# A change to a kernel

A Trainium2 kernel in raw Bass. Each change is traced through the code before it is run; then its result is given, and at the end why.

## The inputs

From the reference program:

~~~python
kernel_name = 'mk_gnn_resnorm_d2_gnn_r64_9df5e3'
~~~

The reference program's inputs, by name, type and shape:

~~~text
x: float32 [100000, 64]
src: int32 [25000]
dst: int32 [25000]
edge_attr_16: float32 [25000, 16]
edge_attr_3: float32 [25000, 3]
L0_gnn_W: float32 [64, 256]
L0_gnn_W_edge: float32 [16, 256]
L0_gnn_att_src: float32 [4, 64]
L0_gnn_att_dst: float32 [4, 64]
L0_gnn_att_edge: float32 [4, 64]
L0_gnn_bias: float32 [256]
L0_gnn_Wp: float32 [256, 64]
L0_gnn_bp: float32 [64]
L0_gnn_gamma: float32 [64]
L0_gnn_beta: float32 [64]
L1_gnn_Wd1: float32 [3, 64]
L1_gnn_bd1: float32 [64]
L1_gnn_g1: float32 [64]
L1_gnn_b1: float32 [64]
L1_gnn_Wd2: float32 [64, 64]
L1_gnn_bd2: float32 [64]
L1_gnn_g2: float32 [64]
L1_gnn_b2: float32 [64]
L1_gnn_W1: float32 [64, 64]
L1_gnn_W2: float32 [64, 64]
L1_gnn_W3: float32 [64, 64]
~~~

## The kernel

This version passes the check below. Parts that the changes do not touch are left out, as marked.

~~~python
import concourse.bass as bass
from concourse import mybir
from contextlib import ExitStack
N, E, F, H = 100000, 25000, 64, 4
# ... lines 5 to 10 stand in the diff
UNITS = 50
TILES = 4 * UNITS
EP = UNITS * COLS
QR = TILES // 2
PAIRS = UNITS // 2
CH = 12
ALU = mybir.AluOpType
ACT = mybir.ActivationFunctionType
AX = mybir.AxisListType
fp32, bf16, i32 = mybir.dt.float32, mybir.dt.bfloat16, mybir.dt.int32
# ... lines 21 to 34 left out
class Unit:
    def __init__(self, i, off):
        self.i, self.off = i, off
    def back(self, n):
        return Unit(self.i, self.off - n)
    def count(self, n=1):
        return self.i * 4 + (self.off + n)
    def halves(self, n=0):
# ... lines 43 to 65 stand in the diff
MAGIC = float(0x5F1FFFF9)
def root_step(nc, dve, k, v, w, ta, tb, step, before, made):
    c1, c2 = 0.703952253, 0.703952253 * 2.38924456
    if k > 1:
        dve.wait_ge(step, (ROOT_STEPS - 1) * before + (k - 1))
    if k == 1:
        nc.vector.tensor_scalar(ta.bitcast(i32), v.bitcast(i32), 1, None, ALU.arith_shift_right).then_inc(step, 1)
    if k == 2:
        nc.vector.tensor_scalar(tb.bitcast(i32), ta.bitcast(i32), -1.0, MAGIC, ALU.mult, ALU.add).then_inc(step, 1)
    if k == 3:
        nc.vector.scalar_tensor_tensor(ta, tb, -c1, tb, ALU.mult, ALU.mult).then_inc(step, 1)
    if k == 4:
        nc.vector.tensor_tensor(ta, ta, v, ALU.mult).then_inc(step, 1)
    if k == 5:
        nc.vector.scalar_tensor_tensor(tb, ta, c2, tb, ALU.add, ALU.mult).then_inc(step, 1)
    if k == 6:
        nc.vector.scalar_tensor_tensor(ta, tb, -0.5, tb, ALU.mult, ALU.mult).then_inc(step, 1)
    if k == 7:
        nc.vector.tensor_tensor(ta, ta, v, ALU.mult).then_inc(step, 1)
    if k == 8:
        nc.vector.scalar_tensor_tensor(w, ta, 1.5, tb, ALU.add, ALU.mult).then_inc(made, 1)
ROOT_STEPS = 8
def slots(eng, total, skew, body, ahead=0):
# ... lines 89 to 96 left out
def gnn(nc, x, gidx, drow, dblk, eaT, ea3, p64, p128, out):
    x1 = nc.dram_tensor("x1_table", [N, F], fp32, kind="Internal").ap()
    logit_rows = nc.dram_tensor("logit_rows", [CH, EP], fp32, kind="Internal").ap()
# ... lines 100 to 102 left out
    with ExitStack() as ctx:
        def sb(name, shape, dt=fp32):
            return ctx.enter_context(nc.sbuf_tensor(name, shape, dt))
        def sem(name):
            return ctx.enter_context(nc.semaphore(name))
        def places(ph, phase):
            def buffer(name, shape, dt=fp32):
                return ph.enter_context(nc.sbuf_tensor(f"{phase}_{name}", shape, dt))
# ... lines 111 to 117 stand in the diff
        XT = sb("XT", [128, EP])
        def c64(n):
            return prm64[:, P64[n][0]:P64[n][1]]
        def c128(n):
            return prm[:, P128[n][0]:P128[n][1]]
        ident, Cm = c128("ident"), c128("C")
# ... lines 124 to 130 stand in the diff
        CG = sb("CG", [128, 128])
        Wd1 = sb("Wd1", [7, 128])
        b2row = sb("b2row", [1, 128])
# ... lines 134 to 141 left out
        s_prm, s_pe0, s_ev0, s_pe1, s_z0, s_gix = (sem(n) for n in (
            "params_loaded", "products_made", "products_copied", "beta_projected", "zeroed", "indices_loaded"))
        with nc.Block() as block:
            @block.sync
            def _(sp):
                sp.dma_start(prm64[:, :], p64).then_inc(s_prm, 16)
                sp.dma_start(prm[:, :], p128).then_inc(s_prm, 16)
                sp.dma_start(gix[:, :], gidx).then_inc(s_gix, 16)
                sp.wait_ge(s_gix, 16)
            @block.tensor
            def _(pe):
# ... lines 153 to 163 left out
                    nc.tensor.matmul(bank[4][:, 0:1], Wp[:, h, :], c64("bias")[:, h:h + 1],
                                     start=(h == 0), stop=(h == H - 1))
                nc.tensor.matmul(bank[5][:, 0:1], Cm, c128("beta"), start=True, stop=True)
                nc.tensor.matmul(bank[0][0:1, 256:384], c128("bd2"), Cm, start=True, stop=True)
# ... lines 168 to 179 stand in the diff
                for s in range(2):
                    nc.vector.tensor_copy(headsel[32 * s:32 * s + 24, :, :],
                                          c128("head")[0:24, :].rearrange("r (h m) -> r h m", h=H))
# ... lines 183 to 185 left out
                nc.vector.tensor_copy(Mblk[64:128, 64:128], bank[1][64:128, 0:F])
                nc.vector.tensor_copy(Wal[0:64, 0:4], bank[2][0:64, 0:4])
                nc.vector.tensor_copy(Wal[64:128, 0:4], bank[2][64:128, 4:8])
# ... lines 189 to 196 stand in the diff
                nc.vector.tensor_scalar(CG[:, :], Cm, c128("gamma"), None, ALU.mult)
                nc.vector.memset(ones[:, :], 1.0)
                nc.vector.tensor_copy(Wd1[:, :], bank[6][0:7, 0:128])
                nc.vector.tensor_copy(Wd2[:, :], bank[7][:, 0:128])
                nc.vector.tensor_scalar(c128("Wqq")[0:64, :], c128("Wqq")[0:64, :], -1.0, None, ALU.mult).then_inc(s_ev0, 1)
                for k in range(3):
                    src = b2row if k % 2 == 0 else b2rest
                    if k == 0:
                        nc.vector.tensor_copy(b2row[:, :], bank[0][0:1, 256:384]).then_inc(s_b2, 1)
# ... lines 206 to 212 left out
                        nc.vector.tensor_tensor(left[:, :], src[:, :], b2part[:, :], ALU.subtract).then_inc(s_b2, 1)
                        dve.wait_ge(s_b2, 2 * k + 3)
# ... lines 215 to 220 stand in the diff
            xT = [sbp(f"xT{i}", [128, COLS]) for i in range(4)]
            ex = [sbp(f"ex{i}", [128, COLS]) for i in range(2)]
# ... lines 223 to 255 stand in the diff
                    t = table[n0:n0 + NODES, :]
# ... lines 257 to 262 stand in the diff
                def load(u):
                    atleast(sp, xt_made, u.count(-3))
                    sp.dma_start(rows[u.off % 4][:, :], node_rows(x, u)).then_inc(x_loaded[u.off % 4], 16)
                def store(u):
                    b = u.off % 2
                    sp.wait_ge(out_made, u.count(1))
                    if u.static() and u.count(0) == DENSE - 1:
# ... lines 270 to 331 stand in the diff
                    pe.wait_ge(x_loaded[u.off % 4], u.quarters(1) * 16)
                    atleast(pe, x_copied, u.count(0))
                    for j in range(4):
                        last = nc.tensor.transpose(pT[:, j * 128:(j + 1) * 128],
                                                   rows[u.off % 4][:, j * 128:(j + 1) * 128], ident)
                    last.then_inc(xt_made, 1)
                def project(u):
# ... lines 339 to 446 stand in the diff
                    atleast(dve, h_made, u.count(0))
# ... lines 448 to 536 stand in the diff
        firsts = sb("firsts", [128, TILES])
        with ExitStack() as ph:
            sbp, semp = places(ph, "weigh")
# ... lines 540 to 562 left out
            ids_loaded, masks_made = semp("ids_loaded"), semp("masks_made")
            loaded, ends_made, turned, chained, back, stepped, weights_done, exps_asked, exps_made, saved = (
                semp(n) for n in ("loaded", "ends_made", "turned", "chained", "back", "stepped", "weights_done",
# ... lines 566 to 589 left out
            def _(pe):
                for n, (c0_, c1_, forward, maxima) in enumerate(ROUNDS):
                    groups = [(c0_, maxima), (maxima, c1_)] if maxima else [(c0_, c1_)]
                    pe.wait_ge(ends_made, n + 1)
                    for g, (a, b) in enumerate(groups):
                        for k in range(2):
                            for h in range(2):
                                last = nc.tensor.transpose(bank[2 * g + k][0:b - a, h * QR:(h + 1) * QR],
                                                           ends[:, k, h, a:b], ident[0:QR, 0:QR])
                    last.then_inc(turned, 1)
                    pe.wait_ge(chained, n + 1)
                    for g, (a, b) in enumerate(groups):
                        for h in range(2):
                            first = h * QR + (0 if forward else 1)
                            last = nc.tensor.transpose(bank[4 + h][0:QR, a:b], chain[0:b - a, g, first:first + QR],
                                                       ident[0:b - a, 0:b - a])
                    last.then_inc(back, 1)
            @block.scalar
            def _(act):
                act.wait_ge(exps_asked, 1)
                nc.scalar.activation(val[:, :, 0:4, :], peak[:, :, :, :], ACT.Exp)
                nc.scalar.activation(loop[:, :, :, :], tmp[:, :, :, :], ACT.Exp).then_inc(exps_made, 1)
            @block.vector
            def _(dve):
# ... lines 614 to 620 left out
                def scans(n, out_, from_, initial):
                    c0_, c1_, forward, maxima = ROUNDS[n]
                    for h in range(2):
                        for c in range(c0_, c1_):
                            o, f = out_[:, h, c, :], from_[:, h, c, :]
                            if forward and c < maxima:
                                last = nc.vector.tensor_tensor_scan(o, drop[:, h, :], f, initial(h, c), ALU.add, ALU.max)
                            elif forward:
                                last = nc.vector.tensor_tensor_scan(o, goes_on[:, h, :], f, initial(h, c), ALU.mult, ALU.add)
# ... lines 630 to 633 left out
                def segment_scan(n, out_, from_):
# ... lines 635 to 644 left out
                    dve.wait_ge(turned, n + 1)
# ... lines 646 to 663 left out
                    last.then_inc(chained, 1)
# ... lines 665 to 718 left out
        with ExitStack() as ph:
            sbp, semp = places(ph, "first")
# ... lines 721 to 736 left out
            w_loaded = [semp(f"w_loaded{i}") for i in range(2)]
            scattered = [semp(f"scattered{i}") for i in range(2)]
            stored = [semp(f"stored{i}") for i in range(2)]
            (spread_made, z_made, z_used, halfway, crossed, summed, xd_copied,
             e_made, g_made, h_made, hc_made, sq_made, var_made, rows_made, v1_made, roots_made, root_steps, scaled,
             yc_made, squared, s_made, v2_made, xr_made, a_staged, b_staged, cleared, flagged) = (semp(n) for n in (
# ... lines 743 to 750 left out
            def _(sp):
                def load(u):
                    b = u.off % 2
                    atleast(sp, summed, u.count(-1))
                    for s in range(2):
                        sp.dma_start(wt[b][32 * s:32 * s + 24, :], weight_rows[:, columns(u, s)]).then_inc(w_loaded[b], 16)
                        sp.dma_start(mask[b][64 * s:64 * s + 64, :],
                                     mask_rows[2:3, columns(u, s)].to_broadcast([64, COLS])).then_inc(w_loaded[b], 16)
# ... lines 759 to 824 left out
                def centre(u):
                    pe.wait_ge(h_made, u.count(1))
                    atleast(pe, sq_made, u.count(0))
                    nc.tensor.matmul(pH[:, :], Cm, hb[:, :], start=True, stop=True).then_inc(hc_made, 1)
# ... lines 829 to 832 left out
                        last = nc.tensor.matmul(pR[:, 2 * j:2 * j + 2], sq[:, j * 128:(j + 1) * 128], c128("ind"),
                                                start=True, stop=True)
                    last.then_inc(var_made, 1)
                def to_rows(u, j):
                    if j == 0:
                        atleast(pe, yc_made, u.count(0))
                    c = slice(j * 128, (j + 1) * 128)
                    nc.tensor.matmul(pG[:, c], hc[:, c], CG[:, :], start=True, stop=True)
                    nc.tensor.matmul(pC[:, c], xd[u.off % 4][:, c], Cm, start=True, stop=True).then_inc(rows_made, 1)
# ... lines 842 to 871 left out
                def square(u):
                    act.wait_ge(hc_made, u.count(1))
                    atleast(act, rows_made, u.count(0) * 4)
                    nc.scalar.activation(sq[:, :], pH[:, :], ACT.Square, bias=ncbeta[:, :])
                    nc.scalar.activation(hc[:, :], pH[:, :], ACT.Identity, bias=ncbeta[:, :]).then_inc(sq_made, 1)
                def square_y(u):
                    act.wait_ge(yc_made, u.count(1))
                    atleast(act, s_made, u.count(0))
                    nc.scalar.activation(q2[:, :, :], yc[u.off % 2][:, :, :], ACT.Square, scale=F ** -0.5).then_inc(squared, 1)
# ... lines 881 to 908 left out
                def elu(u):
                    dve.wait_ge(e_made, u.count(1))
                    atleast(dve, h_made, u.count(0))
                    nc.vector.scalar_tensor_tensor(gb[:, :], ex[:, :], 1.0, rl[:, :], ALU.min, ALU.add).then_inc(g_made, 1)
                def residual(u):
                    atleast(dve, hc_made, u.count(0))
                    dve.wait_ge(g_made, u.count(1))
                    dve.wait_ge(xd_copied, u.count(1))
                    nc.vector.tensor_tensor(hb[:, :], gb[:, :], xd[u.off % 4][:, :], ALU.add).then_inc(h_made, 1)
                def add_eps(u):
                    dve.wait_ge(var_made, u.count(1))
                    atleast(dve, roots_made, u.count(0))
                    nc.vector.tensor_scalar(v[:, 0:8], pR[:, 0:8], EPS, None, ALU.add).then_inc(v1_made, 1)
# ... lines 922 to 943 left out
                def add_scaled(u):
                    dve.wait_ge(scaled, u.count(1))
                    atleast(dve, xr_made, u.count(-1))
                    nc.vector.tensor_tensor(yc[u.off % 2][:, :, :], yb[:, :, :], pC[:, :].rearrange("p (r f) -> p r f", f=F),
                                            ALU.add).then_inc(yc_made, 1)
# ... lines 949 to 1064 left out
                    def square(n, u):
                        act.wait_ge(lin[n], u.count(1))
                        atleast(act, smd[n], u.count(0))
                        nc.scalar.activation(sq[n][:, :, :], pL[n][u.off % 2][:, :].rearrange("p (r f) -> p r f", f=F),
                                             ACT.Square, scale=F ** -0.5).then_inc(sqd[n], 1)
# ... lines 1070 to 1090 left out
                    def sum_squares(n, u):
                        dve.wait_ge(sqd[n], u.count(1))
                        atleast(dve, vmd[n], u.count(0))
                        nc.vector.tensor_reduce(s2[n][:, :], sq[n][:, :, :], AX.X, ALU.add).then_inc(smd[n], 1)
                    def add_eps(n, u):
                        dve.wait_ge(smd[n], u.count(1))
                        atleast(dve, roots_made, u.count(2 * n))
                        nc.vector.tensor_scalar(v[:, 8 * n:8 * n + 8], s2[n][:, :], EPS, None, ALU.add).then_inc(vmd[n], 1)
# ... lines 1099 to 1291 left out
                    def square(u):
                        act.wait_ge(cen_made, u.count(1))
                        atleast(act, s2_made, u.count(0))
                        nc.scalar.activation(sqr[:, :, :], cen[u.off % 2][:, :, :], ACT.Square, scale=F ** -0.5).then_inc(sqr_made, 1)
# ... lines 1296 to 1362 left out
                    def centre(u):
                        dve.wait_ge(nmean_made, u.count(1))
                        atleast(dve, out_made, u.count(-1))
                        nc.vector.tensor_tensor(cen[u.off % 2][:, :, :], res[:, :, :],
                                                nmean[:, :].unsqueeze(2).to_broadcast([128, 4, F]), ALU.add).then_inc(cen_made, 1)
                    def sum_squares(u):
                        dve.wait_ge(sqr_made, u.count(1))
                        nc.vector.tensor_reduce(s2[:, :], sqr[:, :, :], AX.X, ALU.add).then_inc(s2_made, 1)
                    def add_eps(u):
                        dve.wait_ge(s2_made, u.count(1))
                        nc.vector.tensor_scalar(v[:, :], s2[:, :], EPS, None, ALU.add).then_inc(v_made, 1)
                    def root(u, k):
                        if u.valid(UNITS):
                            if k == 1:
                                dve.wait_ge(v_made, u.count(1))
                            root_step(nc, dve, k, v[:, :], w[:, :], ta[:, :], tb[:, :], root_steps, u.count(0), roots_made)
# ... lines 1379 to 1439 left out
    edge = np.array([-1], np.int32)
    before, after = np.concatenate([edge, d[:-1]]), np.concatenate([d[1:], edge])
    dblk = np.stack([blocks(before), blocks(d), blocks(after)], axis=1)
    drow = np.stack([rows(d), rows(after), rows(before)], axis=1)
    eaT = np.concatenate([a["edge_attr_16"].T, np.zeros((16, pad), np.float32)], axis=1)
# ... lines 1445 to 1496 left out
~~~

## The check

Each version is built for the chip and then run in the instruction-level simulator with its race detector on. The run must end, and the outputs must be finite and agree with the reference within bounds. A version can fail by a data race, a semaphore race, a deadlock, NaN or inf, wrong values, a read of memory that it has not written, or a refusal by the build. The simulator fills memory that was never written with NaN and refuses most reads of bytes that still belong to an earlier tile.

## Change 1, to the kernel above

~~~diff
--- before.py
+++ after.py
@@ -5,6 +5,7 @@
 EPS = 1e-5
 BIG = 1.0e30
 SKIP = 8388608.0
+EXP_AND_LN = 6
 COLS = 512
 NODES = 2 * COLS
 DENSE = -(-N // NODES)
@@ -43,23 +44,19 @@
         return self.i * 2 + (self.off // 2 + n)
     def quarters(self, n=0):
         return self.i + (self.off // 4 + n)
-    def edge(self, n):
-        return EdgeUnit(self.i, (self.off - 1) // 2 - n)
+    def edges(self, n=0):
+        return EdgePair(self.i, self.off // 4 - n)
     def static(self):
         return isinstance(self.i, int)
     def valid(self, n):
         return not self.static() or 0 <= self.count(0) < n
-class EdgeUnit:
+class EdgePair:
     def __init__(self, i, off):
         self.i, self.off = i, off
     def count(self, n=1):
-        return self.i * 2 + (self.off + n)
-    def halves(self, n=0):
-        return self.i + (self.off // 2 + n)
-    def next(self):
-        return EdgeUnit(self.i, self.off + 1)
-    def valid(self, n):
-        return not isinstance(self.i, int) or 0 <= self.count(0) < n
+        return self.i + (self.off + n)
+    def valid(self):
+        return not isinstance(self.i, int) or 0 <= self.count(0) < PAIRS
 def atleast(eng, sem, value):
     if not isinstance(value, int) or value > 0:
         eng.wait_ge(sem, value)
@@ -111,7 +108,9 @@
             def semaphore(name):
                 return ph.enter_context(nc.semaphore(f"{phase}_{name}"))
             return buffer, semaphore
-        bank = [ctx.enter_context(nc.psum_tensor(f"bank{i}", [128, COLS], fp32)) for i in range(8)]
+        twin = [ctx.enter_context(nc.psum_tensor(f"twin{i}", [128, 2 * COLS], fp32)) for i in range(2)]
+        bank = [twin[i // 2][:, (i % 2) * COLS:(i % 2 + 1) * COLS] for i in range(4)]
+        bank += [ctx.enter_context(nc.psum_tensor(f"bank{i}", [128, COLS], fp32)) for i in range(4, 8)]
         prm64 = sb("prm64", [64, W64])
         prm = sb("prm", [128, W128])
         gix = sb("gix", [128, UNITS * 8], i32)
@@ -124,7 +123,10 @@
         Mstack = sb("Mstack", [128, H, F])
         Mblk = sb("Mblk", [128, 128])
         Wal = sb("Wal", [128, CH])
-        WalE = sb("WalE", [16, CH])
+        WalE = sb("WalE", [48, CH])
+        AC = sb("AC", [128, 256])
+        nbeta = sb("nbeta", [128, 1])
+        eps1, eps2 = sb("eps1", [128, 1]), sb("eps2", [128, 1])
         c0 = sb("c0", [128, 1])
         c0x = sb("c0x", [128, 1])
         ncbeta = sb("ncbeta", [128, 1])
@@ -168,12 +170,15 @@
                 nc.tensor.matmul(bank[6][0:7, 0:128], c128("Wd1T"), Cm, start=True, stop=True)
                 nc.tensor.matmul(bank[7][:, 0:128], c128("Wd2T"), Cm, start=True, stop=True).then_inc(s_pe0, 1)
                 pe.wait_ge(s_ev0, 2)
-                nc.tensor.matmul(bank[5][:, 3:4], Mblk[:, :], c128("beta"), start=True, stop=True).then_inc(s_pe1, 1)
+                nc.tensor.matmul(bank[5][:, 3:4], Mblk[:, :], c128("beta"), start=True, stop=True)
+                nc.tensor.matmul(bank[1][:, 128:256], Cm, CG[:, :], start=True, stop=True).then_inc(s_pe1, 1)
             @block.vector
             def _(dve):
                 nc.vector.memset(Mblk[:, :], 0.0)
                 nc.vector.memset(b2parts[:, :, :], 0.0)
                 nc.vector.memset(Wal[:, :], 0.0)
+                nc.vector.memset(eps1[:, :], EPS)
+                nc.vector.memset(eps2[:, :], EPS * EPS)
                 nc.vector.memset(WalE[:, :], 0.0).then_inc(s_z0, 1)
                 dve.wait_ge(s_z0, 1)
                 dve.wait_ge(s_prm, 32)
@@ -189,8 +194,11 @@
                 nc.vector.tensor_copy(Wal[64:128, 8:12], bank[2][64:128, 0:4]).then_inc(s_ev0, 1)
                 dve.wait_ge(s_ev0, 1)
                 nc.vector.tensor_tensor(Wal[64:128, 8:12], Wal[64:128, 8:12], bank[2][64:128, 4:8], ALU.add)
-                nc.vector.tensor_copy(WalE[:, 0:4], bank[3][0:16, 0:4])
-                nc.vector.tensor_copy(WalE[:, 4:8], bank[3][0:16, 0:4])
+                for e in range(2):
+                    nc.vector.tensor_copy(WalE[32 * e:32 * e + 16, 0:4], bank[3][0:16, 0:4])
+                    nc.vector.tensor_copy(WalE[32 * e:32 * e + 16, 4:8], bank[3][0:16, 0:4])
+                nc.vector.tensor_copy(AC[:, 128:256], Cm)
+                nc.vector.tensor_scalar(nbeta[:, :], c128("beta"), -1.0, None, ALU.mult)
                 nc.vector.tensor_tensor(c0[:, :], bank[4][:, 0:1], c128("bp"), ALU.add)
                 nc.vector.tensor_scalar(ncbeta[:, :], bank[5][:, 0:1], -1.0, None, ALU.mult)
                 nc.vector.tensor_scalar(minus[:, :], ident, -1.0, None, ALU.mult)
@@ -215,6 +223,7 @@
                 dve.wait_ge(s_ev0, 2)
                 dve.wait_ge(s_pe1, 1)
                 nc.vector.tensor_tensor(c0x[:, :], c0[:, :], bank[5][:, 3:4], ALU.subtract)
+                nc.vector.tensor_copy(AC[:, 0:128], bank[1][:, 128:256])
         with ExitStack() as ph:
             sbp, semp = places(ph, "dense")
             rows = [sbp(f"rows{i}", [128, 8 * F]) for i in range(4)]
@@ -223,33 +232,31 @@
             rl = [sbp(f"rl{i}", [128, COLS]) for i in range(2)]
             gb = sbp("gb", [128, COLS])
             hb = [sbp(f"hb{i}", [128, COLS]) for i in range(2)]
-            sq = [sbp(f"sq{i}", [128, COLS]) for i in range(2)]
-            hc = [sbp(f"hc{i}", [128, COLS]) for i in range(2)]
+            hq = [sbp(f"hq{i}", [128, 8, F]) for i in range(2)]
             yb = sbp("yb", [128, 8, F])
             yc = [sbp(f"yc{i}", [128, 8, F]) for i in range(4)]
             q2 = [sbp(f"q2{i}", [128, 8, F]) for i in range(2)]
-            s2 = sbp("s2", [128, 8])
-            v, w, ta, tb = (sbp(n, [128, 24]) for n in ("v", "w", "ta", "tb"))
+            v = [sbp(f"v{i}", [128, 16]) for i in range(2)]
+            ln = sbp("ln", [128, 24])
+            w = [sbp(f"w{i}", [128, 24]) for i in range(2)]
             xr = [sbp(f"xr{i}", [128, 8, F]) for i in range(2)]
             orow = [sbp(f"orow{i}", [128, 8, F]) for i in range(2)]
-            stage = [sbp(f"stage{i}", [128, 8], i32) for i in range(2)]
             pairs = [sbp(f"pairs{i}", [128, 4, 2 * F]) for i in range(2)]
-            eab = [sbp(f"eab{i}", [16, COLS]) for i in range(2)]
-            lrow = [sbp(f"lrow{i}", [CH, COLS]) for i in range(2)]
-            pT, pH, pR, pA = bank[0], bank[1], bank[2], bank[3]
-            pG, pX, pP = [bank[4], bank[5]], bank[6], bank[7]
+            turned = [sbp(f"turned{i}", [128, COLS]) for i in range(2)]
+            eab = sbp("eab", [48, COLS])
+            lrow = sbp("lrow", [48, COLS])
+            pGC, pT, pP, pX, pA = twin, bank[4], bank[5], bank[6], bank[7]
             x_loaded = [semp(f"x_loaded{i}") for i in range(4)]
             stored = [semp(f"stored{i}") for i in range(2)]
-            (xt_made, x_copied, p_made, e_made, g_made, h_made, hc_made, sq_made, var_made, g_rows_made, v1_made,
-             scaled, y_made, y_squared, y_summed, v2_made, out_made) = (semp(n) for n in (
-                 "xt_made", "x_copied", "p_made", "e_made", "g_made", "h_made", "hc_made", "sq_made", "var_made",
-                 "g_rows_made", "v1_made", "scaled", "y_made", "y_squared", "y_summed", "v2_made", "out_made"))
-            v_cleared, root_steps, roots_made = semp("v_cleared"), semp("root_steps"), semp("roots_made")
+            (xt_made, x_copied, p_made, e_made, g_made, h_made, gc_made, hq_made, v1_made, x_rows_made, scaled, y_made,
+             y_squared, s2_made, lns_made, roots_made, out_made, v_cleared) = (semp(n) for n in (
+                 "xt_made", "x_copied", "p_made", "e_made", "g_made", "h_made", "gc_made", "hq_made", "v1_made",
+                 "x_rows_made", "scaled", "y_made", "y_squared", "s2_made", "lns_made", "roots_made", "out_made",
+                 "v_cleared"))
             gathered = [semp(f"gathered{i}") for i in range(2)]
-            ea_loaded = [semp(f"ea_loaded{i}") for i in range(2)]
-            l_stored = [semp(f"l_stored{i}") for i in range(2)]
-            sources_staged, targets_staged, pair_turned, pair_copied, l_made, l_copied = (semp(n) for n in (
-                "sources_staged", "targets_staged", "pair_turned", "pair_copied", "l_made", "l_copied"))
+            ea_loaded, l_stored, l_made, l_copied = (semp(n) for n in ("ea_loaded", "l_stored", "l_made", "l_copied"))
+            pair_turned, pair_copied, pair_kept = ([semp(f"{n}{i}") for i in range(2)] for n in (
+                "pair_turned", "pair_copied", "pair_kept"))
             def node_rows(table, u):
                 if u.static():
                     n0 = min(u.count(0) * NODES, N - NODES)
@@ -257,6 +264,8 @@
                 else:
                     t = table[bass.ds(u.count(0) * NODES, NODES), :]
                 return t.rearrange("(p r) f -> p (r f)", p=128)
+            def edge_columns(p, k):
+                return bass.ds(p.count(0) * (2 * COLS) + k * COLS, COLS)
             block = ph.enter_context(nc.Block())
             @block.sync
             def _(sp):
@@ -270,62 +279,51 @@
                         sp.wait_ge(stored[1 - b], 32 * ((DENSE - 2) // 2 + 1))
                     sp.dma_start(node_rows(x1, u), xr[b][:, :, :].rearrange("p r f -> p (r f)")).then_inc(stored[b], 16)
                     sp.dma_start(node_rows(out, u), orow[b][:, :, :].rearrange("p r f -> p (r f)")).then_inc(stored[b], 16)
-                def load_attributes(e):
-                    atleast(sp, l_made, e.count(-1))
-                    sp.dma_start(eab[e.off % 2][:, :], eaT[:, bass.ds(e.count(0) * COLS, COLS)])\
-                        .then_inc(ea_loaded[e.off % 2], 16)
-                def store_logits(e):
-                    sp.wait_ge(l_copied, e.count(1))
-                    sp.dma_start(logit_rows[:, bass.ds(e.count(0) * COLS, COLS)], lrow[e.off % 2][:, :])\
-                        .then_inc(l_stored[e.off % 2], 16)
+                def load_attributes(p):
+                    atleast(sp, l_made, p.count(0))
+                    for k in range(2):
+                        sp.dma_start(eab[32 * k:32 * k + 16, :], eaT[:, edge_columns(p, k)]).then_inc(ea_loaded, 16)
+                def keep_pairs(p, k):
+                    sp.wait_ge(pair_copied[k], p.count(1))
+                    sp.dma_start(XT[:, edge_columns(p, k)], turned[k][:, :]).then_inc(pair_kept[k], 16)
+                def store_logits(p):
+                    sp.wait_ge(l_copied, p.count(1))
+                    for k in range(2):
+                        sp.dma_start(logit_rows[:, edge_columns(p, k)], lrow[32 * k:32 * k + CH, :]).then_inc(l_stored, 16)
                 def slot(u):
                     if u.static() and u.count(0) == 0:
                         for ahead in range(3):
                             load(Unit(0, ahead))
                     if u.back(-3).valid(DENSE):
                         load(u.back(-3))
-                    if u.off % 2 == 1:
-                        if u.edge(0).valid(UNITS):
-                            load_attributes(u.edge(0))
-                        if u.edge(2).valid(UNITS):
-                            store_logits(u.edge(2))
-                    if u.back(5).valid(DENSE):
-                        store(u.back(5))
+                    if u.off % 4 == 0 and u.edges(1).valid():
+                        keep_pairs(u.edges(1), 0)
+                    if u.off % 4 == 2 and u.edges(1).valid():
+                        keep_pairs(u.edges(1), 1)
+                    if u.off % 4 == 3 and u.edges(1).valid():
+                        store_logits(u.edges(1))
+                    if u.off % 4 == 3 and u.edges().valid():
+                        load_attributes(u.edges())
+                    if u.back(6).valid(DENSE):
+                        store(u.back(6))
                 slots(sp, DENSE, 6, slot, ahead=4)
                 for b in range(2):
                     sp.wait_ge(stored[b], 32 * (DENSE // 2))
-                    sp.wait_ge(l_stored[b], 16 * (UNITS // 2))
+                for k in range(2):
+                    sp.wait_ge(pair_kept[k], 16 * PAIRS)
+                sp.wait_ge(l_stored, 32 * PAIRS)
             @block.gpsimd
             def _(pool):
-                def stage_sources(e):
-                    if e.valid(UNITS):
-                        atleast(pool, gathered[e.off % 2], e.halves(0) * 128)
-                        nc.gpsimd.tensor_copy(stage[e.off % 2][:, 0:4], gix[:, bass.ds(e.count(0) * 8, 4)])\
-                            .then_inc(sources_staged, 1)
-                def stage_targets(e):
-                    nc.gpsimd.tensor_copy(stage[e.off % 2][:, 4:8], gix[:, bass.ds(e.count(0) * 8 + 4, 4)])\
-                        .then_inc(targets_staged, 1)
-                def gather(e, js):
-                    a = e.off % 2
-                    for j in js:
+                pool.wait_ge(s_gix, 16)
+                for e in range(UNITS):
+                    b = e % 2
+                    if e > 1:
+                        pool.wait_ge(pair_turned[b], e // 2)
+                    for j in range(8):
                         pool.indirect_dma_start(
-                            out=pairs[a][:, j % 4, F * (j // 4):F * (j // 4) + F], out_offset=None, in_=x,
-                            in_offset=bass.IndirectOffsetOnAxis(ap=stage[a][:, j:j + 1], axis=0))\
-                            .then_inc(gathered[a], 16)
-                def edge_unit(e):
-                    atleast(pool, pair_turned, e.count(-1))
-                    pool.wait_ge(sources_staged, e.count(1))
-                    stage_targets(e)
-                    gather(e, range(4))
-                    pool.wait_ge(targets_staged, e.count(1))
-                    stage_sources(e.next())
-                    gather(e, range(4, 8))
-                def slot(u):
-                    if u.static() and u.count(0) == 0:
-                        stage_sources(EdgeUnit(0, 0))
-                    if u.off % 2 == 1 and u.edge(0).valid(UNITS):
-                        edge_unit(u.edge(0))
-                slots(pool, DENSE, 6, slot)
+                            out=pairs[b][:, j % 4, F * (j // 4):F * (j // 4) + F], out_offset=None, in_=x,
+                            in_offset=bass.IndirectOffsetOnAxis(ap=gix[:, 8 * e + j:8 * e + j + 1], axis=0))\
+                            .then_inc(gathered[b], 16)
             @block.tensor
             def _(pe):
                 def turn_rows(u):
@@ -339,108 +337,133 @@
                     pe.wait_ge(x_copied, u.count(1))
                     atleast(pe, e_made, u.count(0))
                     nc.tensor.matmul(pP[:, :], Mblk[:, :], xT[u.off % 4][:, :], start=True, stop=True).then_inc(p_made, 1)
-                def centre(u):
+                def rows_of_h(u):
+                    b = u.off % 2
                     pe.wait_ge(h_made, u.count(1))
-                    atleast(pe, sq_made, u.count(0))
-                    nc.tensor.matmul(pH[:, :], Cm, hb[u.off % 2][:, :], start=True, stop=True).then_inc(hc_made, 1)
-                def variance(u):
-                    b = u.off % 2
-                    pe.wait_ge(sq_made, u.count(1))
-                    atleast(pe, v1_made, u.count(0))
+                    atleast(pe, scaled, u.count(-1))
+                    atleast(pe, hq_made, u.count(-1))
                     for j in range(4):
-                        last = nc.tensor.matmul(pR[:, 2 * j:2 * j + 2], sq[b][:, j * 128:(j + 1) * 128], c128("ind"),
+                        last = nc.tensor.matmul(pGC[b][:, j * 256:(j + 1) * 256], hb[b][:, j * 128:(j + 1) * 128], AC[:, :],
                                                 start=True, stop=True)
-                    last.then_inc(var_made, 1)
-                def to_rows(u):
-                    b = u.off % 2
-                    atleast(pe, scaled, u.count(-1))
-                    for j in range(4):
-                        c = slice(j * 128, (j + 1) * 128)
-                        nc.tensor.matmul(pG[b][:, c], hc[b][:, c], CG[:, :], start=True, stop=True)
-                def x_to_rows(u):
+                    last.then_inc(gc_made, 1)
+                def rows_of_x(u):
                     atleast(pe, y_made, u.count(0))
                     for j in range(4):
                         c = slice(j * 128, (j + 1) * 128)
                         last = nc.tensor.matmul(pX[:, c], xT[u.off % 4][:, c], Cm, start=True, stop=True)
-                    last.then_inc(g_rows_made, 1)
-                def turn_pairs(e):
-                    a = e.off % 2
-                    pe.wait_ge(gathered[a], e.halves(1) * 128)
-                    atleast(pe, l_copied, e.count(0))
+                    last.then_inc(x_rows_made, 1)
+                def turn_pairs(p, k):
+                    pe.wait_ge(gathered[k], p.count(1) * 128)
+                    if k == 0:
+                        atleast(pe, l_copied, p.count(0))
+                    else:
+                        pe.wait_ge(pair_copied[0], p.count(1))
                     for j in range(4):
-                        last = nc.tensor.transpose(pA[:, j * 128:(j + 1) * 128], pairs[a][:, j, :], ident)
-                    last.then_inc(pair_turned, 1)
-                def logits(e):
-                    a = e.off % 2
-                    pe.wait_ge(pair_copied, e.count(1))
-                    pe.wait_ge(ea_loaded[a], e.halves(1) * 16)
-                    nc.tensor.matmul(pA[0:CH, :], Wal[:, :], XT[:, bass.ds(e.count(0) * COLS, COLS)],
-                                     start=True, stop=False)
-                    nc.tensor.matmul(pA[0:CH, :], WalE[:, :], eab[a][:, :], start=False, stop=True).then_inc(l_made, 1)
+                        last = nc.tensor.transpose(pA[:, j * 128:(j + 1) * 128], pairs[k][:, j, :], ident)
+                    last.then_inc(pair_turned[k], 1)
+                def logits(p):
+                    pe.wait_ge(pair_copied[1], p.count(1))
+                    pe.wait_ge(ea_loaded, p.count(1) * 32)
+                    for k in range(2):
+                        nc.tensor.matmul(pA[32 * k:32 * k + CH, :], Wal[:, :], turned[k][:, :], start=True, stop=False)
+                    for k in range(2):
+                        last = nc.tensor.matmul(pA[32 * k:32 * k + CH, :], WalE[32 * k:32 * k + 16, :],
+                                                eab[32 * k:32 * k + 16, :], start=False, stop=True)
+                    last.then_inc(l_made, 1)
                 def slot(u):
+                    if u.back(1).valid(DENSE):
+                        project(u.back(1))
                     if u.valid(DENSE):
                         turn_rows(u)
+                    if u.back(3).valid(DENSE):
+                        rows_of_x(u.back(3))
                     if u.back(2).valid(DENSE):
-                        variance(u.back(2))
-                        to_rows(u.back(2))
-                    if u.valid(DENSE):
-                        project(u)
-                    if u.back(1).valid(DENSE):
-                        centre(u.back(1))
-                    if u.back(2).valid(DENSE):
-                        x_to_rows(u.back(2))
-                    if u.off % 2 == 1 and u.edge(1).valid(UNITS):
-                        turn_pairs(u.edge(1))
-                    if u.off % 2 == 0 and u.edge(1).valid(UNITS):
-                        logits(u.edge(1))
+                        rows_of_h(u.back(2))
+                    if u.off % 4 == 3 and u.edges().valid():
+                        turn_pairs(u.edges(), 0)
+                    if u.off % 4 == 1 and u.edges(1).valid():
+                        turn_pairs(u.edges(1), 1)
+                    if u.off % 4 == 2 and u.edges(1).valid():
+                        logits(u.edges(1))
                 slots(pe, DENSE, 6, slot)
             @block.scalar
             def _(act):
-                def copy_x(u):
-                    act.wait_ge(xt_made, u.count(1))
-                    atleast(act, g_rows_made, u.count(-3))
-                    nc.scalar.activation(xT[u.off % 4][:, :], pT[:, :], ACT.Identity, bias=c128("beta")).then_inc(x_copied, 1)
+                act.add_instruction(mybir.InstLoadActFuncSet(
+                    name=nc.get_next_instruction_name(), engine=mybir.EngineType.Activation, act_func_set_id=EXP_AND_LN))
+                def square_y(u):
+                    b = u.off % 2
+                    act.wait_ge(y_made, u.count(1))
+                    atleast(act, s2_made, u.count(-1))
+                    nc.scalar.activation(q2[b][:, :, :], yc[u.off % 4][:, :, :], ACT.Square, scale=F ** -0.5).then_inc(y_squared, 1)
+                def roots(u):
+                    b = u.off % 2
+                    if u.valid(DENSE):
+                        act.wait_ge(v1_made, u.count(1))
+                    if u.back(2).valid(DENSE):
+                        act.wait_ge(s2_made, u.count(-1))
+                    atleast(act, roots_made, u.count(0))
+                    nc.scalar.activation(ln[:, 0:16], v[b][:, :], ACT.Ln, bias=eps1[:, :])
+                    nc.scalar.activation(ln[:, 16:24], v[b][:, 8:16], ACT.Ln, scale=1.0 + EPS, bias=eps2[:, :])\
+                        .then_inc(lns_made, 1)
+                    act.wait_ge(lns_made, u.count(1))
+                    atleast(act, out_made, u.count(-3) if u.valid(DENSE) else min(u.count(-3), DENSE))
+                    atleast(act, scaled, u.count(-1) if u.valid(DENSE) else min(u.count(-1), DENSE))
+                    nc.scalar.activation(w[b][:, :], ln[:, :], ACT.Exp, scale=-0.5).then_inc(roots_made, 1)
                 def elu_parts(u):
                     b = u.off % 2
                     act.wait_ge(p_made, u.count(1))
                     atleast(act, g_made, u.count(-1))
                     nc.scalar.activation(ex[b][:, :], pP[:, :], ACT.Exp, bias=c0x[:, :])
                     nc.scalar.activation(rl[b][:, :], pP[:, :], ACT.Relu, bias=c0x[:, :]).then_inc(e_made, 1)
-                def square(u):
-                    b = u.off % 2
-                    act.wait_ge(hc_made, u.count(1))
-                    atleast(act, g_rows_made, u.count(-1))
-                    nc.scalar.activation(sq[b][:, :], pH[:, :], ACT.Square, bias=ncbeta[:, :])
-                    nc.scalar.activation(hc[b][:, :], pH[:, :], ACT.Identity, bias=ncbeta[:, :]).then_inc(sq_made, 1)
-                def square_y(u):
-                    b = u.off % 2
-                    act.wait_ge(y_made, u.count(1))
-                    atleast(act, y_summed, u.count(-1))
-                    nc.scalar.activation(q2[b][:, :, :], yc[u.off % 4][:, :, :], ACT.Square, scale=F ** -0.5).then_inc(y_squared, 1)
-                def copy_pairs(e):
-                    act.wait_ge(pair_turned, e.count(1))
-                    nc.scalar.activation(XT[:, bass.ds(e.count(0) * COLS, COLS)], pA[:, :], ACT.Copy).then_inc(pair_copied, 1)
-                def copy_logits(e):
-                    a = e.off % 2
-                    act.wait_ge(l_made, e.count(1))
-                    atleast(act, l_stored[a], e.halves(0) * 16)
-                    nc.scalar.activation(lrow[a][:, :], pA[0:CH, :], ACT.Copy).then_inc(l_copied, 1)
+                def copy_x(u):
+                    act.wait_ge(xt_made, u.count(1))
+                    atleast(act, x_rows_made, u.count(-3))
+                    nc.scalar.activation(xT[u.off % 4][:, :], pT[:, :], ACT.Identity, bias=c128("beta")).then_inc(x_copied, 1)
+                def square_h(u):
+                    b = u.off % 2
+                    act.wait_ge(gc_made, u.count(1))
+                    atleast(act, v1_made, u.count(-1))
+                    nc.scalar.activation(hq[b][:, :, :].rearrange("p (j s) f -> p j (s f)", j=4),
+                                         pGC[b][:, :].rearrange("p (j m) -> p j m", j=4)[:, :, 128:256],
+                                         ACT.Square, scale=F ** -0.5).then_inc(hq_made, 1)
+                def copy_pairs(p, k):
+                    act.wait_ge(pair_turned[k], p.count(1))
+                    atleast(act, pair_kept[k], p.count(0) * 16)
+                    atleast(act, l_made, p.count(0))
+                    nc.scalar.activation(turned[k][:, :], pA[:, :], ACT.Copy).then_inc(pair_copied[k], 1)
+                def copy_logits(p):
+                    act.wait_ge(l_made, p.count(1))
+                    atleast(act, l_stored, p.count(0) * 32)
+                    for k in range(2):
+                        last = nc.scalar.activation(lrow[32 * k:32 * k + CH, :], pA[32 * k:32 * k + CH, :], ACT.Copy)
+                    last.then_inc(l_copied, 1)
                 def slot(u):
+                    if u.static() and u.count(0) == 0:
+                        act.wait_ge(v_cleared, 1)
+                    if u.back(4).valid(DENSE):
+                        square_y(u.back(4))
+                    if u.back(3).valid(DENSE + 2):
+                        roots(u.back(3))
+                    if u.back(1).valid(DENSE):
+                        elu_parts(u.back(1))
                     if u.valid(DENSE):
                         copy_x(u)
-                    if u.back(3).valid(DENSE):
-                        square_y(u.back(3))
-                    if u.valid(DENSE):
-                        elu_parts(u)
-                    if u.back(1).valid(DENSE):
-                        square(u.back(1))
-                    if u.off % 2 == 1 and u.edge(1).valid(UNITS):
-                        copy_pairs(u.edge(1))
-                    if u.off % 2 == 0 and u.edge(1).valid(UNITS):
-                        copy_logits(u.edge(1))
+                    if u.back(2).valid(DENSE):
+                        square_h(u.back(2))
+                    if u.off % 4 == 3 and u.edges().valid():
+                        copy_pairs(u.edges(), 0)
+                    if u.off % 4 == 1 and u.edges(1).valid():
+                        copy_pairs(u.edges(1), 1)
+                    if u.off % 4 == 2 and u.edges(1).valid():
+                        copy_logits(u.edges(1))
                 slots(act, DENSE, 6, slot)
             @block.vector
             def _(dve):
+                def sum_h(u):
+                    b = u.off % 2
+                    dve.wait_ge(hq_made, u.count(1))
+                    atleast(dve, roots_made, u.count(-1))
+                    nc.vector.tensor_reduce(v[b][:, 0:8], hq[b][:, :, :], AX.X, ALU.add).then_inc(v1_made, 1)
                 def elu(u):
                     b = u.off % 2
                     dve.wait_ge(e_made, u.count(1))
@@ -448,89 +471,56 @@
                     nc.vector.scalar_tensor_tensor(gb[:, :], ex[b][:, :], 1.0, rl[b][:, :], ALU.min, ALU.add).then_inc(g_made, 1)
                 def residual(u):
                     b = u.off % 2
-                    atleast(dve, hc_made, u.count(-1))
+                    atleast(dve, gc_made, u.count(-1))
                     dve.wait_ge(g_made, u.count(1))
-                    nc.vector.tensor_tensor(hb[b][:, :], gb[:, :], xT[u.off % 4][:, :], ALU.add).then_inc(h_made, 1)
-                def add_eps(u):
-                    dve.wait_ge(var_made, u.count(1))
-                    atleast(dve, roots_made, u.count(0))
-                    nc.vector.tensor_scalar(v[:, 0:8], pR[:, 0:8], EPS, None, ALU.add).then_inc(v1_made, 1)
-                def root(u, k):
-                    if k == 1:
-                        if u.valid(DENSE):
-                            dve.wait_ge(v1_made, u.count(1))
-                        atleast(dve, v2_made, u.count(-1))
-                    if k == ROOT_STEPS:
-                        atleast(dve, out_made, u.count(-2) if u.valid(DENSE) else min(u.count(-2), DENSE))
-                        atleast(dve, scaled, u.count(0) if u.valid(DENSE) else DENSE)
-                    root_step(nc, dve, k, v[:, :], w[:, :], ta[:, :], tb[:, :], root_steps, u.count(0), roots_made)
+                    nc.vector.scalar_tensor_tensor(hb[b][:, :], xT[u.off % 4][:, :], nbeta[:, :], gb[:, :], ALU.add, ALU.add)\
+                        .then_inc(h_made, 1)
+                def sum_y(u):
+                    b = u.off % 2
+                    dve.wait_ge(y_squared, u.count(1))
+                    atleast(dve, roots_made, u.count(1))
+                    nc.vector.tensor_reduce(v[b][:, 8:16], q2[b][:, :, :], AX.X, ALU.add).then_inc(s2_made, 1)
                 def scale(u):
                     b = u.off % 2
                     dve.wait_ge(roots_made, u.count(1))
-                    dve.wait_ge(g_rows_made, u.count(1))
                     atleast(dve, y_made, u.count(0))
-                    nc.vector.tensor_tensor(yb[:, :, :], pG[b][:, :].rearrange("p (r f) -> p r f", f=F),
-                                            w[:, 0:8].unsqueeze(2).to_broadcast([128, 8, F]), ALU.mult).then_inc(scaled, 1)
+                    nc.vector.tensor_tensor(yb[:, :, :].rearrange("p (j s) f -> p j s f", j=4),
+                                            pGC[b][:, :].rearrange("p (j m f) -> p j m f", j=4, f=F)[:, :, 0:2, :],
+                                            w[b][:, 0:8].rearrange("p (j s) -> p j s", j=4).unsqueeze(3)
+                                            .to_broadcast([128, 4, 2, F]), ALU.mult).then_inc(scaled, 1)
+                def finish(u):
+                    b = u.off % 2
+                    dve.wait_ge(roots_made, u.count(3))
+                    atleast(dve, stored[b], u.halves(0) * 32)
+                    nc.vector.tensor_tensor(xr[b][:, :, :], yc[u.off % 4][:, :, :],
+                                            w[b][:, 8:16].unsqueeze(2).to_broadcast([128, 8, F]), ALU.mult)
+                    nc.vector.tensor_tensor(orow[b][:, :, :], yc[u.off % 4][:, :, :],
+                                            w[b][:, 16:24].unsqueeze(2).to_broadcast([128, 8, F]), ALU.mult)\
+                        .then_inc(out_made, 1)
                 def add_scaled(u):
                     dve.wait_ge(scaled, u.count(1))
+                    dve.wait_ge(x_rows_made, u.count(1))
                     atleast(dve, out_made, u.count(-3))
                     nc.vector.tensor_tensor(yc[u.off % 4][:, :, :], yb[:, :, :], pX[:, :].rearrange("p (r f) -> p r f", f=F),
                                             ALU.add).then_inc(y_made, 1)
-                def sum_squares(u):
-                    b = u.off % 2
-                    dve.wait_ge(y_squared, u.count(1))
-                    atleast(dve, v2_made, u.count(0))
-                    nc.vector.tensor_reduce(s2[:, :], q2[b][:, :, :], AX.X, ALU.add).then_inc(y_summed, 1)
-                def keep_sums(u):
-                    dve.wait_ge(y_summed, u.count(1))
-                    dve.wait_ge(roots_made, u.count(2))
-                    nc.vector.tensor_scalar(v[:, 8:16], s2[:, :], EPS, None, ALU.add)
-                    nc.vector.tensor_scalar(v[:, 16:24], s2[:, :], 1.0 + EPS, EPS * EPS, ALU.mult, ALU.add)\
-                        .then_inc(v2_made, 1)
-                def finish_x1(u):
-                    b = u.off % 2
-                    dve.wait_ge(roots_made, u.count(3))
-                    atleast(dve, stored[b], u.halves(0) * 32)
-                    nc.vector.tensor_tensor(xr[b][:, :, :], yc[u.off % 4][:, :, :],
-                                            w[:, 8:16].unsqueeze(2).to_broadcast([128, 8, F]), ALU.mult)
-                def finish_out(u):
-                    nc.vector.tensor_tensor(orow[u.off % 2][:, :, :], yc[u.off % 4][:, :, :],
-                                            w[:, 16:24].unsqueeze(2).to_broadcast([128, 8, F]), ALU.mult)\
-                        .then_inc(out_made, 1)
                 def slot(u):
                     if u.static() and u.count(0) == 0:
-                        nc.vector.memset(v[:, :], 1.0).then_inc(v_cleared, 1)
+                        nc.vector.memset(v[0][:, :], 1.0)
+                        nc.vector.memset(v[1][:, :], 1.0).then_inc(v_cleared, 1)
                         dve.wait_ge(v_cleared, 1)
-                    has_roots = u.back(2).valid(DENSE + 2)
-                    if u.back(1).valid(DENSE):
-                        elu(u.back(1))
+                    if u.back(3).valid(DENSE):
+                        sum_h(u.back(3))
                     if u.back(2).valid(DENSE):
-                        add_eps(u.back(2))
-                    if has_roots:
-                        root(u.back(2), 1)
-                    if u.back(1).valid(DENSE):
-                        residual(u.back(1))
-                    if has_roots:
-                        root(u.back(2), 2)
+                        elu(u.back(2))
+                        residual(u.back(2))
+                    if u.back(4).valid(DENSE):
+                        sum_y(u.back(4))
+                    if u.back(3).valid(DENSE):
+                        scale(u.back(3))
                     if u.back(5).valid(DENSE):
-                        finish_x1(u.back(5))
-                    if has_roots:
-                        root(u.back(2), 3)
-                    if u.back(5).valid(DENSE):
-                        finish_out(u.back(5))
-                    if has_roots:
-                        root(u.back(2), 4)
+                        finish(u.back(5))
                     if u.back(3).valid(DENSE):
-                        sum_squares(u.back(3))
-                    if has_roots:
-                        for k in range(5, ROOT_STEPS + 1):
-                            root(u.back(2), k)
-                    if u.back(2).valid(DENSE):
-                        scale(u.back(2))
-                    if u.back(3).valid(DENSE):
-                        keep_sums(u.back(3))
-                    if u.back(2).valid(DENSE):
-                        add_scaled(u.back(2))
+                        add_scaled(u.back(3))
                 slots(dve, DENSE, 6, slot)
         last_rows = sb("last_rows", [128, TILES], i32)
         first_rows = sb("first_rows", [128, TILES], i32)
~~~

### Trace

1. Hunks in order.
 - Constant `EXP_AND_LN = 6`. `EdgeUnit` becomes `EdgePair`, counted one per four slots.
 - Banks 0-3 become column slices of two 4 KiB `twin` tensors; banks 4-7 stay single.
 - `WalE` grows to [48, CH]. New `AC`, `nbeta`, `eps1`, `eps2`.
 - Setup: one more matmul into `bank[1][:, 128:256]`, memsets, `WalE` filled twice, `AC` filled in two halves.
 - Dense buffers: `sq`, `hc`, `s2`, `ta`, `tb`, `stage` go; `hq`, `ln`, `turned`, paired `v`/`w` come; `eab` and `lrow` become single. PSUM: `pGC, pT, pP, pX, pA = twin, bank[4]..bank[7]`.
 - SP: pair loads, `keep_pairs` into `XT`, `store_logits`; `store` moves to `back(6)`.
 - Pool: 50 static edge units. PE, ACT and DVE bodies and slot orders are rewritten; the root becomes Ln then Exp.

2. Is setup ordered? The `bank[1]` matmul sits behind `pe.wait_ge(s_ev0, 2)`. The second increment is on the `Wqq` op, after the `Mblk` copy out of `bank[1]` and after `CG`. Both matmuls precede `.then_inc(s_pe1, 1)`, and DVE reads `bank[5]` and `bank[1]` after `dve.wait_ge(s_pe1, 1)`. Meanwhile DVE's printed reads are of `bank[0]`, another bank. The `WalE` copies to partition 32 follow the wait on `s_z0`, so the memset precedes them; columns 8:12 stay zero.

3. Is the algebra kept? Before: hc = C(h+beta) - C·beta, then hc^T·CG. `residual` now adds `nbeta` to `xT`, which carries beta, giving h without beta. `AC[:, 0:128]` is Cm^T·CG, and the other half is Cm, so one matmul gives rows of G and centred h. `square_h` takes columns 128:256 of each 256; 8 groups of 64 after "(j s)" match the `pX` order. The mean square uses scale F**-0.5. Ln with bias EPS, and with scale 1+EPS and bias EPS², equals the removed `keep_sums` formulas; Exp with -0.5 gives the inverse root.

4. Are PSUM spans legal? `j*256` with N=256 puts two outputs in each 2 KiB bank, none crossing. `start=True` on the second clears bits, not data, as the Trainium skill's PSUM page states, and nothing accumulates there. `scale` has one PSUM input, and its operands have three free dims at most. Engine reads across two banks are permitted.

5. Do the interleaved logits groups clear each other? k=0 writes partitions 0-11, k=1 writes 32-43: different quadrants. That page limits the cleared region to the quadrants written, so both `start=False` matmuls add. `WalE[32:48]` and `eab[32:48]` share row tile 32, and the two row tiles write different quadrants. No conflict.

6. Does ACT collide with DVE on `pGC[b]`? `square_h(u)` and `scale(u)` read the same banks. `scale` waits `roots_made` u+1; `roots(u)` waits `v1_made` u+1; `sum_h` waits `hq_made` u+1. The reads are serial. `rows_of_h(u)` waits `scaled` and `hq_made` at u-1, freeing the buffer of u-2.

7. `v`/`w` by hand. Unit 0: `v[0]` memset, `v_cleared` waited by ACT and DVE, `sum_h(0)` fills 0:8, and `roots(0)` reads defined bytes. `sum_y(0)` waits `roots_made` 1 and writes `v[0][:, 8:16]`; `roots(2)` waits `s2_made` 1. `finish(0)` waits `roots_made` 3. Middle u=50: Exp overwrites `w[0]` after `out_made` 47 (finish(46)) and `scaled` 49 (scale(48)), the last readers. Tail u=99: `s2_made` 98, `out_made` 96, `scaled` 98; all reachable with DENSE=98. `ln` is protected by `roots_made` u and `lns_made` u+1; the first Ln precedes the incrementing one on ACT's strict FIFO.

8. Can `copy_x(u)` overwrite `xT` before `residual(u-4)` reads it? It waits `x_rows_made` u-3, so `rows_of_x(u-4)` is done. PE issued `rows_of_h(u-4)` one slot earlier, after `h_made` u-3. The skill says matmuls finish in program order, so residual(u-4) is past. Closed also for u=4.

9. Other rings. `yc`: `add_scaled(u)` waits `out_made` u-3, so finish(u-4) is done, and that needed square_y(u-4) through `s2_made` and roots. `hb`: `gc_made` u-1. `q2`: `s2_made` u-1. `hq`: `v1_made` u-1. `ex`/`rl`: `g_made` u-1. `pX`: `y_made` u. `pP`: `e_made` u. `pT`: `x_copied` u.

10. Is there a cycle? In slot u: ACT `square_y(u-4)` needs DVE slot u-1; `roots(u-3)` needs DVE's first op of slot u, which needs ACT `square_h(u-3)` of slot u-1; `elu_parts(u-1)` needs PE `project(u-1)`, which needs copy_x(u-1) from slot u-1. PE `rows_of_h(u-2)` needs DVE `residual(u-2)`, which needs ACT and PE of earlier slots; `square_h(u-2)` comes last on ACT. DVE `sum_y(u-4)` and `scale(u-3)` need ACT's first two ops; `add_scaled(u-3)` needs `rows_of_x(u-3)`, placed before `rows_of_h`. `finish(u-5)` needs store(u-7), in SP slot u-1. Every arrow goes back, so no cycle appears.

11. Edge path. p=0: `turn_pairs(0,0)` slot 3, copy slot 3, keep slot 4, `turn_pairs(0,1)` slot 5 after `pair_copied[0]` 1, keep slot 6, logits slot 6 after `ea_loaded` 32, store slot 7, then `load_attributes(1)` after `l_made` 1. p=24: slots 99, 101, 102, 103; 98+6 slots end at 103. `turned[k]` is refilled after `pair_kept[k]` p*16 and `l_made` p; `lrow` after `l_stored` p*32. The Pool waits `pair_turned[b]` e//2 before refilling, so no later gather can satisfy an earlier `gathered` wait. The final SP waits cover 16*25 and 32*25.

12. Could the removed `stage` copies leave indices unordered? `pool.wait_ge(s_gix, 16)` closes it; `gix` is constant in this block.

13. Build questions. The `XT` DMA has a register offset in the free dim of SBUF; the skill's DMA page gives the SBUF base an entry in the DGE table, so it has a form. `InstLoadActFuncSet` with id 6 loads a set meant to hold exp and ln; the skill names such a set but not its number. The cheap functions are in every set. The body of `slots` is left out.

14. Space: `sq`, `hc` and half of `eab` and `lrow` go (12 KiB); `hq` and `turned` add 8 KiB and `AC` 1 KiB, so the dense phase shrinks.

15. Forecast: a pass. The riskiest new access is `copy_x` over `xT`, closed by `atleast(act, x_rows_made, u.count(-3))` with PE order; what remains is the table-set number and builder acceptance.

Verdict before the run: it passes the check (chance of passing: 80 in 100).

### Result

The version passed the check.

## Why change 1 passed

A near version deadlocked:

~~~text
DeadlockException: Deadlock detected!
simulate(): machine quiescent with 23 timeline(s) still parked — deadlock:
  Core 0: PE waits for DVE, DVE waits for SP, SP waits for PE.
  The program has branches, so an instruction said to be still to come may never run.
  Core 0: PE is stuck at I-1887 (Matmult, kernel.py:353): dense_y_made (Sem124) is 6 and must be >= 7. DVE I-2582 (TensorTensor, kernel.py:504) adds 1 on each pass of its loop, and DVE is stuck in that loop at I-2604; 8 more instructions would add to it.
[cut]
~~~

From that version to this one:

~~~diff
--- before.py
+++ after.py
@@ -297,6 +297,4 @@
                     if u.back(-3).valid(DENSE):
                         load(u.back(-3))
-                    if u.off % 4 == 0 and u.edges().valid():
-                        load_attributes(u.edges())
                     if u.off % 4 == 0 and u.edges(1).valid():
                         keep_pairs(u.edges(1), 0)
@@ -305,4 +303,6 @@
                     if u.off % 4 == 3 and u.edges(1).valid():
                         store_logits(u.edges(1))
+                    if u.off % 4 == 3 and u.edges().valid():
+                        load_attributes(u.edges())
                     if u.back(6).valid(DENSE):
                         store(u.back(6))
~~~

The change could most easily have broken in SP's queue. `load_attributes(p)` starts with `atleast(sp, l_made, p.count(0))`, and SP also issues the stores that release DVE's output buffers.

In the near version this call stood at `u.off % 4 == 0`, ahead of `store(u.back(6))`. In SP slot 8, `load_attributes(2)` waits for `l_made` 2, which `logits` of pair 1 raises in PE slot 10. PE is held there earlier, by `rows_of_x` of unit 7: `dense_y_made` is 6 and must be 7. The missing increment is `add_scaled` of unit 6 in DVE slot 9, queued behind `finish` of unit 4, which waits for `stored[0]` at 2 × 32 = 64. That needs unit 2's store, in SP slot 8 behind the blocked load. The message names this PE, DVE, SP ring; the exact SP and DVE waits are likely, worked out from the code, as its visible part does not print them.

In the passing version `if u.off % 4 == 3 and u.edges().valid():` puts the load in slot 11, after unit 2's store, and the logits it needs come in slot 10. The rule that follows: an engine takes its waits in queue order, so a wait must not stand in its queue ahead of an instruction whose increment its own release needs.

The trace in hindsight. No step's conclusion is false. In step 10, "comes last on ACT" holds only among the dense operations: in the printed ACT slot, `copy_pairs` or `copy_logits` follows `square_h` when `u.off % 4` is 1, 2 or 3 and both are valid. Step 11 carries the deciding order: logits in slot 6, then `load_attributes(1)` in slot 7; for pair 2 these become 10 and 11. Step 10's cycle walk omits SP's `l_made` wait, and neither step asks what stands behind that wait on SP, so the real risk is only partly closed; step 15 names `copy_x` instead. Step 13 guessed at builder acceptance and the table set, and steps 10, 11 and 13 leaned on the left-out body of `slots`. The pass settles the build and the results in the simulator. Step 5 leaves out the quoted AWS warning about different row tiles in one bank; on a chip that is not run.

To carry over. When a load that waits on a later stage shares a queue with output stores, compare its slot with the slot of the increment it needs, and check whether that increment depends on a store queued behind it.
